# A change to a kernel

A Trainium2 kernel in Tile for eight cores. Each change is traced through the code before it is run; then its result is given, and at the end why.

## The inputs

From the reference program:

~~~python
kernel_name = 'mk_adj_ffn_d1_adj_r2_d6138a'
_drawn_inputs = setup_float32
def setup_float32(seed: int=0):
    np.random.seed(seed)
    _w = jnp.asarray
    def _rec_inputs():
        import jax
        import jax.numpy as jnp
        _gk = jax.random.key(0)
        x = -0.0005207 + 1.001 * jax.random.normal(jax.random.fold_in(_gk, 1), (4096, 128), jnp.float32)
        _w = (1.0 + jnp.arange(4096, dtype=jnp.float32)) ** (-0.5)
        _w = _w / _w.mean()
        _pij = jnp.clip(0.000976562 * _w[:, None] * _w[None, :], 0.0, 1.0)
        _a = jax.random.uniform(jax.random.fold_in(_gk, 2), (4096, 4096)) < _pij
        _a = jnp.logical_or(_a, jnp.swapaxes(_a, -1, -2))
        _a = jnp.logical_or(_a, jnp.eye(4096, dtype=bool))
        _af = _a.astype(jnp.float32)
        _af = _af * jax.random.uniform(jax.random.fold_in(_gk, 3), (4096, 4096), jnp.float32, 0.05, 2.05)
        adj = _af
        return (x, adj)
    x, adj = _rec_inputs()
    def _L0_gnn_setup():
        import jax, jax.numpy as jnp
        import numpy as np
        N = 4096
        D = 128
        CUTOFF = 1.0
        MU = 1.0
        SIGMA = 0.5
        def sensitivity(r, mu, sigma):
            return jnp.exp(-(1.0 / r - 1.0 / mu) ** 2 / (2.0 * sigma * sigma))
        key = jax.random.key(0)
        k_z, k_d, k_w = jax.random.split(key, 3)
        z = jax.random.normal(k_z, (N, D), dtype=jnp.float32)
        dist_matrix = jax.random.uniform(k_d, (N, N), dtype=jnp.float32) * 2.0 + 0.05
        W = jax.random.normal(k_w, (D, D), dtype=jnp.float32)
        B = jnp.zeros((D,), dtype=jnp.float32)
        return {'z': z, 'dist_matrix': dist_matrix, 'W': W, 'B': B}
    _L0_gnn_all = _L0_gnn_setup()
    _L0_gnn_in = {k: v for k, v in _L0_gnn_all.items() if k in ('W', 'B')}
    del _L0_gnn_all
    def _L0_ffn_setup():
        import jax, jax.numpy as jnp
        import numpy as np
        N_EXPERTS = 8
        TOP_K = 2
        key = jax.random.key(0)
        ks = jax.random.split(key, 5)
        B, T, C, E, H = (8, 1024, 128, 8, 341)
        scale = 1.0 / np.sqrt(C)
        return {'x': jax.random.normal(ks[0], (B, T, C), dtype=jnp.float32), 'router_w': jax.random.normal(ks[1], (E, C), dtype=jnp.float32) * scale, 'w1': jax.random.normal(ks[2], (E, H, C), dtype=jnp.float32) * scale, 'w2': jax.random.normal(ks[3], (E, C, H), dtype=jnp.float32) * (1.0 / np.sqrt(H)), 'w3': jax.random.normal(ks[4], (E, H, C), dtype=jnp.float32) * scale}
    _L0_ffn_all = _L0_ffn_setup()
    _L0_ffn_in = {k: v for k, v in _L0_ffn_all.items() if k in ('router_w', 'w1', 'w2', 'w3')}
    del _L0_ffn_all
    return {'x': x, 'adj': adj, 'L0_gnn_W': _L0_gnn_in['W'], 'L0_gnn_B': _L0_gnn_in['B'], 'L0_ffn_router_w': _L0_ffn_in['router_w'], 'L0_ffn_w1': _L0_ffn_in['w1'], 'L0_ffn_w2': _L0_ffn_in['w2'], 'L0_ffn_w3': _L0_ffn_in['w3']}
def setup_float32(seed=0):
    import zlib
    import numpy as np
    out = dict(_drawn_inputs(seed))
    spreads = {'L0_gnn_B': (0.0, 0.418)}
    factors = {}
    for name, (base, spread) in spreads.items():
        noise = np.random.default_rng([zlib.crc32(name.encode()), seed]).standard_normal(out[name].shape)
        drawn = base * np.exp(spread * noise) if base else spread * noise
        out[name] = jnp.asarray(drawn.astype(out[name].dtype))
    for name, factor in factors.items():
        out[name] = (out[name] * factor).astype(out[name].dtype)
    return out
def setup_inputs():
    return {k: jnp.asarray(v).astype(jnp.bfloat16) for k, v in setup_float32(0).items()}
~~~

## The kernel

This version passes the check below.

~~~python
import math
import concourse.bass as bass
from concourse import mybir
from concourse.kernels.custom_comms.operand import DstId, remote_transfer
from concourse.libnrt import PhysicalAddress, get_dma_mask_from_physical, logical_to_physical_core_id
from concourse.masks import make_identity
A = mybir.ActivationFunctionType
O = mybir.AluOpType
X = mybir.AxisListType.X
BF = mybir.dt.bfloat16
F16 = mybir.dt.float16
F32 = mybir.dt.float32
I16 = mybir.dt.int16
EG = mybir.EngineType
PSUM = bass.MemoryType.PSUM
GROUPS = [list(range(8))]
E, H, C = 8, 341, 128
HC = (128, 128, 85)
WSLOT = 2 * H + 3 * C
B0 = 1.0 / 18.03125
SUM = 8.5
LO_BITS = float(0x3D80)
BIG = 1152.0
BELOW1 = 1.0 - 2.0**-9
PE_SUM = (0, 1, 2)
SIGN = (0, 1, 2)
RT2 = math.sqrt(2.0)
GC = math.sqrt(math.pi) / 2
UNITS = [
    (0, 0, 512),
    (0, 512, 512),
    (0, 1024, 1024),
    (0, 2048, 2048),
    (1, 0, 2048),
    (1, 2048, 2048),
    (2, 0, 2048),
    (2, 2048, 2048),
    (3, 0, 2048),
    (3, 2048, 1024),
    (3, 3072, 1024),
]
NU = len(UNITS)
def input_shard_spec():
    m = ("core_a", "core_b", "hbm")
    return {
        "adj": (m, None),
        "x": (m, None),
        "L0_ffn_w1": (m, None, None),
        "L0_ffn_w2": (m, None, None),
        "L0_ffn_w3": (m, None, None),
    }
def kernel(tc, ins, outs):
    nc = tc.nc
    x, adj = ins["x"], ins["adj"]
    out = outs[0]
    V, S, G, T = nc.vector, nc.scalar, nc.gpsimd, nc.tensor
    with (
        tc.sbuf_pool(name="const", bufs=1) as cp,
        tc.sbuf_pool(name="adj", bufs=6) as ap,
        tc.sbuf_pool(name="work", bufs=3) as wp,
        tc.sbuf_pool(name="small", bufs=2) as sp,
        tc.tile_pool(name="psum", bufs=1, space=PSUM) as pp,
        tc.tile_pool(name="dram", bufs=1, space=bass.MemoryType.DRAM) as dp,
    ):
        def bank(nm, tag="t"):
            return pp.tile([128, 512], F32, name=nm, tag=tag, bufs={"t": 5, "acc": 2, "misc": 1}[tag])
        man = tc.manual_schedule(engines={EG.PE, EG.Activation, EG.DVE, EG.Pool})
        man.__enter__()
        xt = cp.tile([128, 4, C], BF, name="xt")
        adj4 = adj[:, :].rearrange("(p b) j -> b p j", b=4)
        rt = {}
        def load(u):
            b, c0, n = UNITS[u]
            rt[u] = ap.tile([128, n], BF, name=f"r{u}", tag="r")
            nc.sync.dma_start(out=rt[u][:], in_=adj4[b, :, c0 : c0 + n])
        load(0)
        nc.sync.dma_start(out=xt[:], in_=x[:, :].rearrange("(b p) f -> p b f", p=128))
        wg = cp.tile([128, C], BF, name="wg")
        S.dma_start(out=wg[:], in_=ins["L0_gnn_W"][:, :])
        bg = cp.tile([128, C], BF, name="bg")
        S.dma_start(out=bg[:], in_=ins["L0_gnn_B"][:].unsqueeze(0).to_broadcast([128, C]))
        w1 = cp.tile([128, 3, C], BF, name="w1")
        w3 = cp.tile([128, 3, C], BF, name="w3")
        w2 = cp.tile([128, H], BF, name="w2")
        rw = cp.tile([8, C], BF, name="rw")
        for u in range(1, 5):
            load(u)
        for wt, nm in ((w1, "L0_ffn_w1"), (w3, "L0_ffn_w3")):
            nc.sync.dma_start(out=wt[:, 0:2, :], in_=ins[nm][0, 0:256, :].rearrange("(k p) c -> p k c", p=128))
            nc.sync.dma_start(out=wt[0:85, 2, :], in_=ins[nm][0, 256:341, :])
        nc.sync.dma_start(out=w2[:], in_=ins["L0_ffn_w2"][0, :, :])
        nc.sync.dma_start(out=rw[:], in_=ins["L0_ffn_router_w"][:, :])
        xr = cp.tile([128, 4, C], BF, name="xr")
        nc.sync.dma_start(out=xr[:], in_=x[:, :].rearrange("(p b) f -> p b f", b=4))
        for u in range(5, NU):
            load(u)
        ident = cp.tile([128, 128], BF, name="ident")
        make_identity(nc, ident[:])
        identf = cp.tile([128, 128], F16, name="identf")
        G.tensor_copy(identf[:], ident[:])
        cen = cp.tile([128, 128], BF, name="cen")
        V.tensor_scalar(out=cen[:], in0=ident[:], scalar1=-1.0 / C, scalar2=None, op0=O.add)
        zeros = cp.tile([128, 512], BF, name="zeros")
        V.memset(zeros[:], 0.0)
        sumt = cp.tile([128, 1], F32, name="sumt")
        G.memset(sumt[:], SUM)
        identm = cp.tile([128, 128], BF, name="identm")
        V.tensor_scalar(out=identm[:], in0=ident[:], scalar1=-BIG / 2, scalar2=None, op0=O.mult)
        ident85 = cp.tile([128, 128], BF, name="ident85")
        V.tensor_scalar(out=ident85[:], in0=ident[:], scalar1=SUM, scalar2=None, op0=O.mult)
        mhalf = cp.tile([128, 4], F32, name="mhalf")
        G.memset(mhalf[:], -0.5)
        half = cp.tile([128, 8], F32, name="half")
        G.memset(half[:], 0.5)
        epst = cp.tile([128, 1], F32, name="epst")
        G.memset(epst[:], 1e-5)
        warm = cp.tile([128, 1], F32, name="warm")
        S.activation(warm[:], epst[:], A.Derivative_Erf)
        mine = cp.tile([128, 4, C], BF, name="mine")
        msg = cp.tile([128, 8, 4, C], BF, name="msg")
        wmine = cp.tile([128, WSLOT], BF, name="wmine")
        wall = cp.tile([128, 8, WSLOT], BF, name="wall")
        allo = cp.tile([128, 8, 4, C], BF, name="allo")
        G.memset(wmine[:, 2 * H + 2 * C :], 0.0)
        G.memset(allo[:].rearrange("p r b f -> p (r b f)").bitcast(F32), 0.0)
        ccm = tc.collective(replica_groups=GROUPS, shared_outs=[msg[:], wall[:], allo[:]], sems=4)
        cc = ccm.__enter__()
        mv = cp.tile([128, 4, 2], F32, name="mv")
        ve1 = cp.tile([128, 4], F32, name="ve1")
        rs1 = cp.tile([128, 4], F32, name="rs1")
        wc = cp.tile([128, C], BF, name="wc")
        xtT = cp.tile([128, 512], BF, name="xtT")
        mraw = cp.tile([128, 4, C], BF, name="mraw")
        def message():
            sts = [cp.tile([128, V.BN_STATS_DIM], F32, name=f"st{b}") for b in range(4)]
            for b in range(4):
                V.bn_stats(out=sts[b][:], in_=xt[:, b, :])
            for b in range(4):
                V.bn_aggr(out=mv[:, b, :], in_=sts[b][:])
            G.tensor_scalar(out=ve1[:], in0=mv[:, :, 1], scalar1=1.0, scalar2=1e-5, op0=O.mult, op1=O.add)
            G.tensor_tensor(out=rs1[:], in0=ve1[:], in1=mhalf[:], op=O.pow)
            warm_pe(3)
            wcp = bank("wcp", "misc")
            T.matmul(wcp[:, 0:C], cen[:], wg[:], start=True, stop=True)
            S.copy(wc[:], wcp[:, 0:C])
            xp = bank("xp")
            xpb = xp[:].bitcast(BF)[:, 0:512]
            for b in range(4):
                T.transpose(xpb[:, b * 128 : (b + 1) * 128], xt[:, b, :], ident[:])
            S.copy(xtT[:], xpb)
            warm_pe(2)
            mp = bank("mp")
            for b in range(4):
                T.matmul(mp[:, b * C : (b + 1) * C], xtT[:, b * 128 : (b + 1) * 128], wc[:], start=True, stop=True)
            return mp
        def message_act(mp):
            for b in range(4):
                S.activation(mraw[:, b, :], mp[:, b * C : (b + 1) * C], A.Copy, scale=rs1[:, b : b + 1])
        def message_out():
            V.tensor_tensor(
                out=mine[:], in0=mraw[:], in1=bg[:].unsqueeze(1).to_broadcast([128, 4, C]), op=O.add
            )
        y0s, ts, gs, ms, y1s = {}, {}, {}, {}, {}
        def st_t(u):
            st_y0(u)
            st_t2(u)
        def st_y0(u):
            b, c0, n = UNITS[u]
            r = rt[u]
            y0s[u] = wp.tile([128, n], BF, name=f"y0_{u}", tag="y0")
            V.tensor_scalar(
                out=y0s[u][:].bitcast(I16), in0=r[:].bitcast(I16), scalar1=LO_BITS, scalar2=-1.0, op0=O.max, op1=O.mult
            )
        def st_t2(u):
            b, c0, n = UNITS[u]
            ts[u] = wp.tile([128, n], F16, name=f"t_{u}", tag="t")
            V.tensor_tensor(out=ts[u][:], in0=rt[u][:], in1=y0s[u][:], op=O.mult)
        def warm_pe(k):
            for _ in range(k):
                w = bank("warm")
                T.matmul(w[:], zeros[:, 0:128], zeros[:], start=True, stop=True)
        def psplit(u):
            n = UNITS[u][2]
            return 0 if u in (1, 2) else n if n < 2048 else 1536 if u == 8 else 1024
        def st_g(u):
            n = UNITS[u][2]
            h = n // 2
            p = psplit(u)
            y1s[u] = wp.tile([128, n], F16, name=f"y1_{u}", tag="y1", bufs=4)
            if u in PE_SUM:
                gs[u] = ts[u]
                for c in range(p, n, 512):
                    q = slice(c, c + 512)
                    G.tensor_tensor(out=y1s[u][:, q], in0=ts[u][:, q], in1=y0s[u][:, q], op=O.mult)
                return
            gs[u] = wp.tile([128, n], F16, name=f"g_{u}", tag="g")
            if u == NU - 1:
                V.tensor_scalar(out=gs[u][:], in0=ts[u][:], scalar1=1.0, scalar2=SUM, op0=O.mult, op1=O.add)
                return
            S.activation(gs[u][:, 0:h], ts[u][:, 0:h], A.Identity, bias=sumt[:])
            G.tensor_scalar(out=gs[u][:, h:n], in0=ts[u][:, h:n], scalar1=1.0, scalar2=SUM, op0=O.mult, op1=O.add)
            if p < n:
                G.tensor_tensor(out=y1s[u][:, p:n], in0=gs[u][:, p:n], in1=y0s[u][:, p:n], op=O.mult)
        def st_y(u):
            n = UNITS[u][2]
            h = psplit(u)
            if h == 0:
                return
            V.tensor_tensor(out=y1s[u][:, 0:h], in0=gs[u][:, 0:h], in1=y0s[u][:, 0:h], op=O.mult)
        def st_m(u):
            n = UNITS[u][2]
            ms[u] = wp.tile([128, n], BF, name=f"m_{u}", tag="m", bufs=4)
            if u in SIGN:
                S.activation(ms[u][:], rt[u][:], A.Sign, bias=-BELOW1)
                return
            V.tensor_scalar(out=ms[u][:], in0=rt[u][:], scalar1=1.0, scalar2=-BIG, op0=O.is_ge, op1=O.mult)
        wTs = {}
        def st_T(u, qs=None):
            b, c0, n = UNITS[u]
            for q in range(n // 512) if qs is None else qs:
                tp = bank(f"tp{u}_{q}")
                for j in range(4):
                    s = slice(q * 512 + j * 128, q * 512 + (j + 1) * 128)
                    d = tp[:, j * 128 : (j + 1) * 128]
                    T.matmul(d, y1s[u][:, s], identf[:], start=True, stop=False)
                    if u in PE_SUM:
                        T.matmul(d, y0s[u][:, s], ident85[:], start=False, stop=False)
                    T.matmul(d, ms[u][:, s], identm[:] if u in SIGN else ident[:], start=False, stop=True)
                wT = cp.tile([128, 512], BF, name=f"wT{u}_{q}")
                S.activation(
                    wT[:], tp[:], A.Derivative_Erf, bias=RT2 * (B0 * BIG / 2 - 1.0) if u in SIGN else -RT2, scale=-B0 * RT2
                )
                wTs[b, c0 // 512 + q] = wT
        def st_main(u):
            b, c0, n = UNITS[u]
            for q in range(n // 512):
                main(b, c0 // 512 + q)
        accs = {}
        def main(b, k):
            if k == 0:
                accs[b] = bank(f"acc{b}", "acc")
            for j in range(4):
                T.matmul(
                    accs[b][:, 0:C], wTs[b, k][:, j * 128 : (j + 1) * 128], msg[:, k, j, :],
                    start=k == 0 and j == 0, stop=k == 7 and j == 3,
                )
        x2 = cp.tile([128, 4, C], F32, name="x2")
        xn = cp.tile([128, 4, C], BF, name="xn")
        xT = cp.tile([128, 4, 128], BF, name="xT")
        lg = cp.tile([128, 4, 8], F32, name="lg")
        rwT = cp.tile([128, 8], BF, name="rwT")
        mv2, rs2 = {}, {}
        def ln2a(b):
            V.scalar_tensor_tensor(
                out=x2[:, b, :], in0=accs[b][:, 0:C], scalar=GC, in1=xr[:, b, :], op0=O.mult, op1=O.add
            )
            st = sp.tile([128, V.BN_STATS_DIM], F32, tag="st")
            V.bn_stats(out=st[:], in_=x2[:, b, :])
            mv2[b] = cp.tile([128, 2], F32, name=f"mv2_{b}")
            V.bn_aggr(out=mv2[b][:], in_=st[:])
            ve = sp.tile([128, 1], F32, tag="ve")
            G.tensor_scalar(out=ve[:], in0=mv2[b][:, 1:2], scalar1=1.0, scalar2=1e-5, op0=O.mult, op1=O.add)
            rs2[b] = cp.tile([128, 1], F32, name=f"rs2_{b}")
            G.tensor_tensor(out=rs2[b][:], in0=ve[:], in1=mhalf[:, 0:1], op=O.pow)
        def ln2b(b):
            V.tensor_scalar(
                out=xn[:, b, :], in0=x2[:, b, :], scalar1=mv2[b][:, 0:1], scalar2=rs2[b][:], op0=O.subtract, op1=O.mult
            )
        tbs = {}
        def tr(b, evac=True):
            tbs[b] = bank(f"xnT{b}", "misc" if b < 2 else "t")
            tbb = tbs[b][:].bitcast(BF)[:, 0:128]
            T.transpose(tbb, xn[:, b, :], ident[:])
            if evac:
                trc(b)
        def trc(b):
            S.copy(xT[:, b, :], tbs[b][:].bitcast(BF)[:, 0:128])
        def lgp(b):
            T.matmul(tbs[b][:, 256:264], xT[:, b, :], rwT[:], start=True, stop=True)
        def lgc(b):
            V.tensor_copy(lg[:, b, :], tbs[b][:, 256:264])
        gates = cp.tile([128, 4, 8], BF, name="gates")
        sh = [128, 2, 8]
        def gate(g, by_erf):
            bs = slice(2 * g, 2 * g + 2)
            def t(nm, shape=sh):
                return cp.tile(shape, F32, name=f"{nm}_{g}")
            top, d, mk, ex, ge = t("top"), t("d"), t("mk"), t("ex"), t("ge")
            zs, ss, dn, rd = (t(nm, [128, 2]) for nm in ("zs", "ss", "dn", "rd"))
            if by_erf:
                z = t("z")
                for b in range(2):
                    V.max(out=top[:, b, :], in_=lg[:, 2 * g + b, :])
                    V.tensor_tensor(
                        out=d[:, b, :], in0=top[:, b, 0:1].to_broadcast([128, 8]), in1=lg[:, 2 * g + b, :], op=O.subtract
                    )
                    G.tensor_tensor(out=z[:, b, :], in0=d[:, b, :], in1=half[:], op=O.pow)
                    yield
            else:
                for b in range(2):
                    V.max(out=top[:, b, :], in_=lg[:, 2 * g + b, :])
                V.tensor_tensor(out=d[:], in0=lg[:, bs, :], in1=top[:, :, 0:1].to_broadcast(sh), op=O.subtract)
                th = t("th")
                yield
                S.activation(th[:], d[:], A.Tanh, scale=0.5)
            V.tensor_tensor(out=mk[:], in0=lg[:, bs, :], in1=top[:, :, 1:2].to_broadcast(sh), op=O.is_ge)
            yield
            if by_erf:
                S.activation(ex[:], z[:], A.Derivative_Erf)
            else:
                den, rec = t("den"), t("rec")
                V.tensor_scalar(out=den[:], in0=th[:], scalar1=-1.0, scalar2=1.0, op0=O.mult, op1=O.add)
                yield
                V.reciprocal(rec[:], den[:])
                yield
                V.scalar_tensor_tensor(out=ex[:], in0=th[:], scalar=1.0, in1=rec[:], op0=O.add, op1=O.mult)
            yield
            V.tensor_tensor(out=ge[:], in0=ex[:], in1=mk[:], op=O.mult)
            V.tensor_reduce(out=zs[:], in_=ex[:], axis=X, op=O.add)
            yield
            V.tensor_reduce(out=ss[:], in_=ge[:], axis=X, op=O.add)
            yield
            V.scalar_tensor_tensor(out=dn[:], in0=zs[:], scalar=1e-9, in1=ss[:], op0=O.mult, op1=O.add)
            yield
            V.reciprocal(rd[:], dn[:])
            yield
            V.tensor_tensor(out=gates[:, bs, :], in0=ge[:], in1=rd[:].unsqueeze(2).to_broadcast(sh), op=O.mult)
        fin = cp.tile([128, 4, C], BF, name="fin")
        XG, H1, SL, HH, Y = {}, {}, {}, {}, {}
        def xtg(g):
            return xT[:, 2 * g : 2 * g + 2, :].rearrange("p b f -> p (b f)")
        gbs = {}
        def gate_dma(g):
            gd = dp.tile([2, 128, E], BF, name=f"gd{g}")
            nc.sync.dma_start(out=gd[:].rearrange("b p e -> p b e"), in_=gates[:, 2 * g : 2 * g + 2, :])
            gbs[g] = cp.tile([128, 256 * E], BF, name=f"gb{g}")
            nc.sync.dma_start(
                out=gbs[g][:], in_=gd[:].rearrange("b p e -> (b p e)").unsqueeze(0).to_broadcast([128, 256 * E])
            )
        def m_gate_pool(g, q):
            XG[g, q] = wp.tile([128, 2, 256], BF, name=f"xg{g}_{q}", tag="xg", bufs=5)
            G.tensor_tensor(
                out=XG[g, q][:], in0=gbs[g][:].rearrange("p (t e) -> p e t", e=E)[:, 2 * q : 2 * q + 2, :],
                in1=xtg(g).unsqueeze(1).to_broadcast([128, 2, 256]), op=O.mult,
            )
        def m_gate(g, q):
            gp = bank(f"gp{g}_{q}", "misc")
            for e in range(2):
                for b in range(2):
                    o = (e * 2 + b) * 128
                    T.matmul(
                        gp[:, o : o + 128],
                        gates[:, 2 * g + b, 2 * q + e : 2 * q + e + 1].to_broadcast([128, 128]),
                        ident[:], start=True, stop=True,
                    )
            XG[g, q] = wp.tile([128, 2, 256], BF, name=f"xg{g}_{q}", tag="xg", bufs=5)
            V.tensor_tensor(
                out=XG[g, q][:], in0=gp[:].rearrange("p (e t) -> p e t", e=2),
                in1=xtg(g).unsqueeze(1).to_broadcast([128, 2, 256]), op=O.mult,
            )
        def m_h1_pe(g, i):
            q, k = divmod(i, 3)
            n, o = HC[k], k * 128
            h1 = bank(f"h1_{g}_{i}")
            for e in range(2):
                T.matmul(
                    h1[0:n, e * 256 : (e + 1) * 256], wall[:, 2 * q + e, o : o + n], xtg(g), start=True, stop=True
                )
            H1[g, i] = h1
        def m_h1(g, i):
            m_h1_pe(g, i)
            m_h1_act(g, i)
        def m_h1_act(g, i):
            n = HC[i % 3]
            h1 = H1[g, i]
            s = wp.tile([128, 512], BF, name=f"s_{g}_{i}", tag="s", bufs=5)
            S.activation(s[0:n, :], h1[0:n, :], A.Silu)
            SL[g, i] = s
        def m_h3(g, i):
            q, k = divmod(i, 3)
            n, o = HC[k], H + k * 128
            h3 = bank(f"h3_{g}_{i}")
            for e in range(2):
                T.matmul(
                    h3[0:n, e * 256 : (e + 1) * 256], wall[:, 2 * q + e, o : o + n], XG[g, q][:, e, :],
                    start=True, stop=True,
                )
            h = wp.tile([128, 512], BF, name=f"h_{g}_{i}", tag="h")
            V.tensor_tensor(out=h[0:n, :], in0=h3[0:n, :], in1=SL[g, i][0:n, :], op=O.mult)
            HH[g, i] = h
        def m_w2(g, i):
            q, k = divmod(i, 3)
            n = HC[k]
            if i == 0:
                Y[g] = bank(f"y{g}", "acc")
                T.matmul(Y[g][:, 0:256], zeros[0:1, 0:128], zeros[0:1, 0:256], start=True, stop=False, skip_group_check=True)
            for e in range(2):
                for b in range(2):
                    T.matmul(
                        Y[g][:, b * C : (b + 1) * C], HH[g, i][0:n, e * 256 + b * 128 : e * 256 + (b + 1) * 128],
                        wall[0:n, 2 * q + e, 2 * H + k * C : 2 * H + (k + 1) * C],
                        start=False, stop=i == 11 and e == 1, skip_group_check=True,
                    )
        def m_out(g):
            bs = slice(2 * g, 2 * g + 2)
            V.tensor_tensor(
                out=fin[:, bs, :], in0=Y[g][:, 0:256].rearrange("p (b f) -> p b f", b=2), in1=x2[:, bs, :], op=O.add
            )
        def weights():
            for wt, o in ((w1, 0), (w3, H)):
                tp = bank("wtp")
                tpb = tp[:].bitcast(BF)
                for k, n in enumerate(HC):
                    T.transpose(tpb[:, k * 128 : k * 128 + n], wt[0:n, k, :], ident[0:n, 0:n])
                S.copy(wmine[:, o : o + H], tpb[:, 0:H])
            tp = bank("wtp2")
            tpb = tp[:].bitcast(BF)[:, 0:384].rearrange("p (k c) -> p k c", k=3)
            for k, n in enumerate(HC):
                T.transpose(tpb[0:n, k, :], w2[:, k * 128 : k * 128 + n], ident[:])
            w2o = wmine[:, 2 * H :].rearrange("p (k c) -> p k c", k=3)
            S.copy(w2o[:, 0:2, :], tpb[:, 0:2, :])
            S.copy(w2o[0:85, 2, :], tpb[0:85, 2, :])
            rp = bank("rp", "misc")
            rpb = rp[:].bitcast(BF)[:, 0:8]
            T.transpose(rpb, rw[:], ident[0:8, 0:8])
            S.copy(rwT[:], rpb)
        def bcast(dst, src, sem):
            inc = cc.remote_dma_broadcast_einops(dst, src, remote_sem=sem, repeat="R p f -> S p R f")
            cc.wait_inc(sem, inc, acquire=[dst])
        def to_rank0(b0, nb, sem):
            for arm in tc.SwitchCoreId([EG.Pool], n=256):
                first = arm.logical - arm.logical % 8
                phys = [logical_to_physical_core_id(first + r, arm.node_id_4, trn_type="TRN2") for r in range(8)]
                rank = phys.index(arm.pa.phys)
                masks = [get_dma_mask_from_physical(p, phys[0]) for p in phys]
                if rank == 0:
                    cc.wait_inc(sem, sum(m.bit_count() for m in masks[1:]), acquire=[allo[:, 1:8, b0 : b0 + nb, :]])
                else:
                    to = PhysicalAddress.from_phys(phys[0])
                    cc.remote_dma_fused(
                        [
                            remote_transfer(
                                dst_ids=[DstId(rid=to.rid, pnc=to.pnc)], dma_engine_mask=masks[rank],
                                remote_sem=sem.sem, src=fin[:, b0 : b0 + nb, :], dst=allo[:, rank, b0 : b0 + nb, :],
                            )
                        ]
                    )
        outv = out[:, :].rearrange("(c p b) f -> p c b f", p=128, b=4)
        def store(b0, nb, eng):
            bs = slice(b0, b0 + nb)
            nc.sync.dma_start(out=outv[:, 0, bs, :], in_=fin[:, bs, :])
            nc.sync.dma_start(out=outv[:, 1:4, bs, :], in_=allo[:, 1:4, bs, :])
            eng.dma_start(out=outv[:, 4:8, bs, :], in_=allo[:, 4:8, bs, :])
        st_t(0)
        st_g(0)
        mp = message()
        st_m(0)
        st_m(1)
        st_t(1)
        st_y(0)
        warm_pe(1)
        st_g(1)
        st_y0(2)
        message_act(mp)
        st_T(0)
        warm_pe(2)
        st_t2(2)
        st_m(2)
        st_g(2)
        message_out()
        bcast(msg[:].rearrange("p r b f -> p r (b f)"), mine[:].rearrange("p b f -> p (b f)"), cc.sems[0])
        st_T(1)
        warm_pe(3)
        gA = gate(0, True)
        for u in range(3, NU):
            st_y0(u)
            st_y(u - 1)
            st_t2(u)
            st_g(u)
            st_m(u)
            if u == 10:
                trc(1)
                lgp(1)
                lgc(1)
                next(gA)
            st_T(u - 1)
            if u == 10:
                st_y(NU - 1)
                st_T(NU - 1)
            if u == 3:
                weights()
            if u == 4:
                bcast(wall[:], wmine[:], cc.sems[1])
            if u == 9:
                lgc(0)
                ln2b(1)
                tr(1, False)
                next(gA)
            for v in {4: (0, 1, 2)}.get(u, (u - 2,) if u > 4 else ()):
                st_main(v)
            if u == 6:
                ln2a(0)
            if u == 7:
                ln2b(0)
                tr(0)
            if u == 8:
                lgp(0)
                ln2a(1)
        ln2a(2)
        next(gA)
        next(gA)
        st_main(NU - 2)
        for i in range(3):
            m_h1_pe(0, i)
        for _ in gA:
            pass
        for i in range(3):
            m_h1_act(0, i)
        gate_dma(0)
        ln2b(2)
        m_gate(0, 0)
        st_main(NU - 1)
        tr(2)
        ln2a(3)
        m_gate_pool(0, 2)
        m_gate_pool(0, 3)
        gB = gate(1, False)
        for g in range(2):
            for i in range(12):
                if g == 0 and i == 4:
                    lgc(3)
                if g == 0 and i >= 4:
                    next(gB, None)
                    next(gB, None)
                m_h3(g, i)
                if g == 0 and i >= 4:
                    next(gB, None)
                    next(gB, None)
                if g == 0 and i == 7:
                    for _ in gB:
                        pass
                    gate_dma(1)
                    for q in range(1, 4):
                        m_gate_pool(1, q)
                if i + 3 < 12:
                    m_h1(g, i + 3)
                elif g == 0:
                    m_h1(1, i + 3 - 12)
                if g == 0 and i == 0:
                    lgp(2)
                if g == 0 and i == 1:
                    lgc(2)
                    ln2b(3)
                if g == 0 and i == 2:
                    tr(3)
                if g == 0 and i == 3:
                    lgp(3)
                if g == 0 and i == 10:
                    m_gate(1, 0)
                if g == 0 and i == 1:
                    m_gate(0, 1)
                if i >= 1:
                    m_w2(g, i - 1)
                elif g == 1:
                    m_w2(0, 11)
                    m_out(0)
                if g == 1 and i == 1:
                    to_rank0(0, 2, cc.sems[2])
                    store(0, 2, nc.sync)
        m_w2(1, 11)
        m_out(1)
        to_rank0(2, 2, cc.sems[3])
        store(2, 2, S)
        man.__exit__(None, None, None)
        ccm.__exit__(None, None, None)
~~~

## The check

Each version is built for the chip and then run in the instruction-level simulator with its race detector on. The run must end, and the outputs must be finite and agree with the reference within bounds. A version can fail by a data race, a semaphore race, a deadlock, NaN or inf, wrong values, a read of memory that it has not written, or a refusal by the build. The simulator fills memory that was never written with NaN and refuses most reads of bytes that still belong to an earlier tile. Tile gives a tile its slot at its first write; tiles of one tag take their slots in the order in which the code first writes them, while other ready work may be reordered; a deadlock over slots is found when the kernel is built. The race detector takes semaphore waits and drains, with what follows from them, as order. Queue order serves between TensorE's matmuls and transposes, except in the row-tile case below; on another engine it does not order a compute instruction's write after an earlier compute instruction's read, whatever the distance. It also counts as data races, when nothing orders them, two engines on one PSUM bank and 32-partition quadrant, reads included; two matmuls from different row tiles of one tiling mode into one bank and quadrant; and two Pool instructions in which different Q7 cores both read or both write the same 16 partitions, the cores being counted from each operand's start partition. A wait on an engine's compute instruction covers its earlier compute instructions. Most reads of SBUF or PSUM bytes last written under another tensor's name are refused, padding included.

## Change 1, to the kernel above

~~~diff
--- before.py
+++ after.py
@@ -266,6 +266,14 @@
             V.tensor_scalar(
                 out=xn[:, b, :], in0=x2[:, b, :], scalar1=mv2[b][:, 0:1], scalar2=rs2[b][:], op0=O.subtract, op1=O.mult
             )
+        def ln2b_pool(b):
+            nm = sp.tile([128, 1], F32, tag="nm")
+            G.tensor_scalar(
+                out=nm[:], in0=mv2[b][:, 0:1], scalar1=rs2[b][:], scalar2=-1.0, op0=O.mult, op1=O.mult
+            )
+            G.tensor_scalar(
+                out=xn[:, b, :], in0=x2[:, b, :], scalar1=rs2[b][:], scalar2=nm[:], op0=O.mult, op1=O.add
+            )
         tbs = {}
         def tr(b, evac=True):
             tbs[b] = bank(f"xnT{b}", "misc" if b < 2 else "t")
@@ -281,39 +289,23 @@
             V.tensor_copy(lg[:, b, :], tbs[b][:, 256:264])
         gates = cp.tile([128, 4, 8], BF, name="gates")
         sh = [128, 2, 8]
-        def gate(g, by_erf):
+        def gate(g):
             bs = slice(2 * g, 2 * g + 2)
             def t(nm, shape=sh):
                 return cp.tile(shape, F32, name=f"{nm}_{g}")
             top, d, mk, ex, ge = t("top"), t("d"), t("mk"), t("ex"), t("ge")
             zs, ss, dn, rd = (t(nm, [128, 2]) for nm in ("zs", "ss", "dn", "rd"))
-            if by_erf:
-                z = t("z")
-                for b in range(2):
-                    V.max(out=top[:, b, :], in_=lg[:, 2 * g + b, :])
-                    V.tensor_tensor(
-                        out=d[:, b, :], in0=top[:, b, 0:1].to_broadcast([128, 8]), in1=lg[:, 2 * g + b, :], op=O.subtract
-                    )
-                    G.tensor_tensor(out=z[:, b, :], in0=d[:, b, :], in1=half[:], op=O.pow)
-                    yield
-            else:
-                for b in range(2):
-                    V.max(out=top[:, b, :], in_=lg[:, 2 * g + b, :])
-                V.tensor_tensor(out=d[:], in0=lg[:, bs, :], in1=top[:, :, 0:1].to_broadcast(sh), op=O.subtract)
-                th = t("th")
+            z = t("z")
+            for b in range(2):
+                V.max(out=top[:, b, :], in_=lg[:, 2 * g + b, :])
+                V.tensor_tensor(
+                    out=d[:, b, :], in0=top[:, b, 0:1].to_broadcast([128, 8]), in1=lg[:, 2 * g + b, :], op=O.subtract
+                )
+                G.tensor_tensor(out=z[:, b, :], in0=d[:, b, :], in1=half[:], op=O.pow)
                 yield
-                S.activation(th[:], d[:], A.Tanh, scale=0.5)
             V.tensor_tensor(out=mk[:], in0=lg[:, bs, :], in1=top[:, :, 1:2].to_broadcast(sh), op=O.is_ge)
             yield
-            if by_erf:
-                S.activation(ex[:], z[:], A.Derivative_Erf)
-            else:
-                den, rec = t("den"), t("rec")
-                V.tensor_scalar(out=den[:], in0=th[:], scalar1=-1.0, scalar2=1.0, op0=O.mult, op1=O.add)
-                yield
-                V.reciprocal(rec[:], den[:])
-                yield
-                V.scalar_tensor_tensor(out=ex[:], in0=th[:], scalar=1.0, in1=rec[:], op0=O.add, op1=O.mult)
+            S.activation(ex[:], z[:], A.Derivative_Erf)
             yield
             V.tensor_tensor(out=ge[:], in0=ex[:], in1=mk[:], op=O.mult)
             V.tensor_reduce(out=zs[:], in_=ex[:], axis=X, op=O.add)
@@ -325,8 +317,32 @@
             V.reciprocal(rd[:], dn[:])
             yield
             V.tensor_tensor(out=gates[:, bs, :], in0=ge[:], in1=rd[:].unsqueeze(2).to_broadcast(sh), op=O.mult)
+        def gate_pool(g):
+            bs = slice(2 * g, 2 * g + 2)
+            def t(nm, shape=sh):
+                return cp.tile(shape, F32, name=f"{nm}_{g}")
+            top, d, mk, ex, ge = t("top"), t("d"), t("mk"), t("ex"), t("ge")
+            th, num, den = t("th"), t("num"), t("den")
+            zs, ss, ze, dn = (t(nm, [128, 2]) for nm in ("zs", "ss", "ze", "dn"))
+            V.max(out=top[:, 0, :], in_=lg[:, 2 * g, :])
+            yield
+            V.max(out=top[:, 1, :], in_=lg[:, 2 * g + 1, :])
+            G.tensor_tensor(out=d[:], in0=lg[:, bs, :], in1=top[:, :, 0:1].to_broadcast(sh), op=O.subtract)
+            yield
+            V.tensor_tensor(out=mk[:], in0=lg[:, bs, :], in1=top[:, :, 1:2].to_broadcast(sh), op=O.is_ge)
+            S.activation(th[:], d[:], A.Tanh, scale=0.5)
+            G.tensor_scalar(out=den[:], in0=th[:], scalar1=-1.0, scalar2=1.0, op0=O.mult, op1=O.add)
+            G.tensor_scalar(out=num[:], in0=th[:], scalar1=1.0, scalar2=1.0, op0=O.mult, op1=O.add)
+            G.tensor_tensor(out=ex[:], in0=num[:], in1=den[:], op=O.divide)
+            G.tensor_tensor(out=ge[:], in0=ex[:], in1=mk[:], op=O.mult)
+            yield
+            V.tensor_reduce(out=zs[:], in_=ex[:], axis=X, op=O.add)
+            V.tensor_reduce(out=ss[:], in_=ge[:], axis=X, op=O.add)
+            G.tensor_scalar(out=ze[:], in0=zs[:], scalar1=1e-9, scalar2=0.0, op0=O.mult, op1=O.add)
+            G.tensor_tensor(out=dn[:], in0=ze[:], in1=ss[:], op=O.add)
+            G.tensor_tensor(out=gates[:, bs, :], in0=ge[:], in1=dn[:].unsqueeze(2).to_broadcast(sh), op=O.divide)
         fin = cp.tile([128, 4, C], BF, name="fin")
-        XG, H1, SL, HH, Y = {}, {}, {}, {}, {}
+        XG, H1, H3, SL, HH, Y = {}, {}, {}, {}, {}, {}
         def xtg(g):
             return xT[:, 2 * g : 2 * g + 2, :].rearrange("p b f -> p (b f)")
         gbs = {}
@@ -343,7 +359,7 @@
                 out=XG[g, q][:], in0=gbs[g][:].rearrange("p (t e) -> p e t", e=E)[:, 2 * q : 2 * q + 2, :],
                 in1=xtg(g).unsqueeze(1).to_broadcast([128, 2, 256]), op=O.mult,
             )
-        def m_gate(g, q):
+        def m_gate(g, q, by_act=False):
             gp = bank(f"gp{g}_{q}", "misc")
             for e in range(2):
                 for b in range(2):
@@ -354,8 +370,12 @@
                         ident[:], start=True, stop=True,
                     )
             XG[g, q] = wp.tile([128, 2, 256], BF, name=f"xg{g}_{q}", tag="xg", bufs=5)
+            src = gp
+            if by_act:
+                src = wp.tile([128, 512], BF, name=f"gs{g}_{q}", tag="gs", bufs=1)
+                S.copy(src[:], gp[:])
             V.tensor_tensor(
-                out=XG[g, q][:], in0=gp[:].rearrange("p (e t) -> p e t", e=2),
+                out=XG[g, q][:], in0=src[:].rearrange("p (e t) -> p e t", e=2),
                 in1=xtg(g).unsqueeze(1).to_broadcast([128, 2, 256]), op=O.mult,
             )
         def m_h1_pe(g, i):
@@ -385,6 +405,10 @@
                     h3[0:n, e * 256 : (e + 1) * 256], wall[:, 2 * q + e, o : o + n], XG[g, q][:, e, :],
                     start=True, stop=True,
                 )
+            H3[g, i] = h3
+        def m_mul(g, i):
+            n = HC[i % 3]
+            h3 = H3[g, i]
             h = wp.tile([128, 512], BF, name=f"h_{g}_{i}", tag="h")
             V.tensor_tensor(out=h[0:n, :], in0=h3[0:n, :], in1=SL[g, i][0:n, :], op=O.mult)
             HH[g, i] = h
@@ -471,7 +495,7 @@
         bcast(msg[:].rearrange("p r b f -> p r (b f)"), mine[:].rearrange("p b f -> p (b f)"), cc.sems[0])
         st_T(1)
         warm_pe(3)
-        gA = gate(0, True)
+        gA = gate(0)
         for u in range(3, NU):
             st_y0(u)
             st_y(u - 1)
@@ -479,23 +503,27 @@
             st_g(u)
             st_m(u)
             if u == 10:
-                trc(1)
-                lgp(1)
                 lgc(1)
                 next(gA)
-            st_T(u - 1)
+            if u == 9:
+                st_T(8, (0, 1))
+                lgc(0)
+                ln2b(1)
+                tr(1)
+                next(gA)
+                st_T(8, (2, 3))
+                lgp(1)
+            else:
+                st_T(u - 1)
             if u == 10:
                 st_y(NU - 1)
+                next(gA)
+                next(gA)
                 st_T(NU - 1)
             if u == 3:
                 weights()
             if u == 4:
                 bcast(wall[:], wmine[:], cc.sems[1])
-            if u == 9:
-                lgc(0)
-                ln2b(1)
-                tr(1, False)
-                next(gA)
             for v in {4: (0, 1, 2)}.get(u, (u - 2,) if u > 4 else ()):
                 st_main(v)
             if u == 6:
@@ -507,66 +535,60 @@
                 lgp(0)
                 ln2a(1)
         ln2a(2)
-        next(gA)
-        next(gA)
-        st_main(NU - 2)
-        for i in range(3):
-            m_h1_pe(0, i)
+        ln2b_pool(2)
         for _ in gA:
             pass
+        gate_dma(0)
+        st_main(NU - 2)
+        m_gate(0, 0)
         for i in range(3):
-            m_h1_act(0, i)
-        gate_dma(0)
-        ln2b(2)
-        m_gate(0, 0)
+            m_h1(0, i)
+        m_h3(0, 0)
+        m_h3(0, 1)
         st_main(NU - 1)
         tr(2)
-        ln2a(3)
-        m_gate_pool(0, 2)
-        m_gate_pool(0, 3)
-        gB = gate(1, False)
-        for g in range(2):
-            for i in range(12):
-                if g == 0 and i == 4:
-                    lgc(3)
-                if g == 0 and i >= 4:
-                    next(gB, None)
-                    next(gB, None)
-                m_h3(g, i)
-                if g == 0 and i >= 4:
-                    next(gB, None)
-                    next(gB, None)
-                if g == 0 and i == 7:
-                    for _ in gB:
-                        pass
-                    gate_dma(1)
-                    for q in range(1, 4):
-                        m_gate_pool(1, q)
-                if i + 3 < 12:
-                    m_h1(g, i + 3)
-                elif g == 0:
-                    m_h1(1, i + 3 - 12)
-                if g == 0 and i == 0:
-                    lgp(2)
-                if g == 0 and i == 1:
-                    lgc(2)
-                    ln2b(3)
-                if g == 0 and i == 2:
-                    tr(3)
-                if g == 0 and i == 3:
-                    lgp(3)
-                if g == 0 and i == 10:
-                    m_gate(1, 0)
-                if g == 0 and i == 1:
-                    m_gate(0, 1)
-                if i >= 1:
-                    m_w2(g, i - 1)
-                elif g == 1:
-                    m_w2(0, 11)
-                    m_out(0)
-                if g == 1 and i == 1:
-                    to_rank0(0, 2, cc.sems[2])
-                    store(0, 2, nc.sync)
+        gB = gate_pool(1)
+        steps = [(g, i) for g in range(2) for i in range(12)]
+        for n, (g, i) in enumerate(steps):
+            m_mul(g, i)
+            if 0 < n < 23:
+                m_h3(*steps[n + 1])
+            if n == 0:
+                ln2a(3)
+                ln2b_pool(3)
+                m_gate_pool(0, 2)
+                m_gate_pool(0, 3)
+                m_gate(0, 1, True)
+            if n + 3 < 24:
+                m_h1(*steps[n + 3])
+            if n == 0:
+                lgp(2)
+            if n == 1:
+                lgc(2)
+                next(gB)
+                tr(3)
+            if n == 2:
+                lgp(3)
+            if n == 3:
+                lgc(3)
+                next(gB)
+            if n == 4:
+                next(gB)
+            if n == 6:
+                for _ in gB:
+                    pass
+                gate_dma(1)
+                for q in range(1, 4):
+                    m_gate_pool(1, q)
+            if n == 9:
+                m_gate(1, 0)
+            if n >= 1:
+                m_w2(*steps[n - 1])
+            if n == 12:
+                m_out(0)
+            if n == 13:
+                to_rank0(0, 2, cc.sems[2])
+                store(0, 2, nc.sync)
         m_w2(1, 11)
         m_out(1)
         to_rank0(2, 2, cc.sems[3])
~~~

### Trace

1. Hunks in order.
 - `ln2b_pool`: new tag `nm` in `sp`; of its two Pool ops the second writes `xn[:, b, :]`.
 - `gate` loses its tanh arm.
 - `gate_pool` is new: tiles `num_1`, `den_1`, `ze_1` and others, Pool `O.divide`.
 - `H3` dict is added; `m_h3` is split into `m_h3` and `m_mul`.
 - `m_gate` gains `by_act`, with a `gs` tile (`wp`, bufs=1) filled from PSUM by `S.copy`.
 - Loop u=9/10: `st_T(8)` is halved around `tr(1)`; `lgp(1)` moves to u=9; two `next(gA)` calls move to u=10.
 - The tail is rewritten as 24 steps over PSUM tags `t` (5), `acc` (2), `misc` (1) and work tags `xg`, `s`, `h`.

2. `ln2b_pool` arithmetic and operands. `nm = mean * rs2 * -1`, then `x2 * rs2 + nm`, which equals `(x2 - mean) * rs2`. All operands are in SBUF, so Pool touches no PSUM. The two pointer scalars `rs2[b][:]` and `nm[:]` are both F32. `mv2[b]` and `rs2[b]` are written in `ln2a(b)`, called just before for b=2 and b=3. `nm` is used twice with bufs=2, so no slot is reused.

3. Does `gate(0)` still run whole and in a legal order? Its yields are b=0, b=1, mk, ex, ge/zs, ss, dn, rd. At u=9, `lgc(0)` precedes the first `next`, which reads `lg[:, 0, :]`. At u=10, `lgc(1)` precedes the second. The two calls after `st_y(NU - 1)` issue `mk` and the `Derivative_Erf` on `z`, whose halves Pool wrote in the first two steps. `for _ in gA` finishes `gates[:, 0:2]` ahead of `gate_dma(0)` and `m_gate(0, 0)`.

4. `gate_pool(1)` values. d = lg - top is at most 0, th = tanh(d/2) lies in [-1, 0], and den = 1 - th lies in [1, 2], so the divide meets no zero. (1+th)/(1-th) = exp(d), as before. `dn = 1e-9*zs + ss`, and ss is at least 1 because the top entry contributes 1. NaN is excluded here. All sources are SBUF (`lg` was copied by `lgc`).
 Order: the n=1 `next` follows `lgc(2)`; the n=3 one follows `lgc(3)`, whose `top[:, 1]` and `d` then read `lg[:, 3]`; n=4 makes mk to ge; n=6 makes the gates, then `gate_dma(1)`. Every tile is written before it is read.
 The Trainium skill does not say whether Pool accepts divide. The passing code runs `O.pow` through the same `G.tensor_tensor`, though that alone does not prove divide; some doubt stays.

5. Misc bank (one slot), after `wcp` and `rp`: xnT0, xnT1, gp0_0, gp0_1, gp1_0. `tr(1)` at u=9 needs xnT0 free; its last reader `lgc(0)` is issued three lines earlier. gp0_0 needs xnT1 free; `lgc(1)` ran at u=10. gp0_1 at n=0 needs the DVE multiply of `m_gate(0, 0)`, issued earlier. gp1_0 at n=9 needs the `S.copy` of n=0. Each wait points back in code order, so no cycle forms.

6. Does the split of `st_T(8)` lose anything? `(0, 1)` then `(2, 3)` covers the four 512-column pieces of unit 8; `st_main(8)` runs at u=10. `ln2b(1)` waits for `rs2[1]` from u=8. `tr(1)` now copies into `xT[:, 1]` itself, and `lgp(1)` follows it.

7. Acc banks: acc2 and acc3 are the last pair. Y[0] opens in `m_w2(0, 0)` at n=1; `ln2a(2)` already read acc2. Y[1] opens at n=13; `ln2a(3)` read acc3 at n=0. The group closes at `m_w2(0, 11)`, n=12, just before `m_out(0)` in the same step. `to_rank0(0, 2, ...)` comes at n=13, after `fin[:, 0:2]` is written.

8. `t` banks (five), suspected of deadlock since xnT2 and xnT3 sit among h1/h3. Order: h1_0, h1_1, h1_2, h3_0, h3_1, xnT2, h1_3, h3_2, h1_4, xnT3, h3_3, h1_5, h3_4, h1_6, h3_5, h1_7.
 Taking slots round: xnT2 waits for Silu 0; h1_3 for Silu 1; h3_2 for Silu 2; h1_4 (n=1) for `m_mul(0, 0)` of n=0; xnT3 (n=1) for `m_mul(0, 1)` at the top of n=1; h3_3 (n=2) for `lgc(2)` of n=1; h3_4 (n=3) for `m_mul` 2; h3_5 (n=4) for `lgc(3)` of n=3; h1_7 (n=4) for `m_mul` 3.
 Middle, n=10: h3 of step 11 follows h1 of step 10, freed by its Silu. Last: h3 of step 23 at n=22 finds earlier tiles consumed. All backward.

9. Coverage: h3 steps 0 and 1 before the loop, then n=1..22 gives steps 2..23. h1: 0..2 before, n=0..20 gives 3..23. `m_mul`: 0..23. `m_w2`: 0..22 in the loop, 23 after it. None is missing or doubled.

10. `xg` slots (5): order (0,0), (0,2), (0,3), (0,1), (1,1), (1,2), (1,3), (1,0). At n=6, (1,2) and (1,3) need two freed. XG(0,0) serves h3 0..2 and XG(0,1) serves h3 3..5, all issued by n=4, so two are free. (1,0) at n=9 can take XG(0,2), whose last h3, step 8, was issued at n=7.
 Under strict rotation, (1,0) would wait for h3 step 11 at n=10. That matmul needs a bank freed by Silu 10 and needs XG(0,3), neither of which depends on the blocked DVE instruction; Silu 10 reuses the `s` slot of step 5, already multiplied. No cycle under either rule.

11. Readers against writers: `m_h3(0, 3)` at n=2 has XG(0,1) from n=0; `m_h3(1, 0)` at n=11 has XG(1,0) from n=9. `m_h1(1, 0)` at n=9 reads `xT[:, 2:4]`, filled by `tr(2)` and by `tr(3)` at n=1. `s` (5): step 5 reuses step 0 at n=2. `h` (3): h at n reuses n-3, whose `m_w2` was issued at n-2. `gs` is written over all 512 columns before its read; rows beyond 85 are never read, since `[0:n]` is kept.

12. Space: const about 94.4 KB, adj 24576, work 83968 including the new 1024 of `gs`, small negligible: about 203 KB against about 212,800 bytes usable, so the margin is about 9.7 KB.

13. Races: every new access is to a Tile-tracked tile, Tile supplies the semaphores, and all new Pool operands start at partition 0, so core shares agree. PSUM readers of `gp` are now ACT or DVE, ordered by bank after PE.

14. Weighing. No certain or schedule-dependent fault was found. The riskiest new access is the `t` bank chain around xnT2/xnT3, closed by `lgc(2)` at n=1 and `lgc(3)` at n=3 preceding the reuses. Residual doubt is Pool divide legality. The forecast is that the version passes.

Verdict before the run: it passes the check (chance of passing: 84 in 100).

### Result

The version was refused by the build.

~~~text
AssertionError: tensor_tensor on nc.gpsimd: divide with in0 dt.float32, in1 dt.float32 and out dt.float32 has no Pool-engine datapath: with a floating-point out the Pool engine runs only pow, or add, subtract and mult on floating-point inputs (neuron-cc: NCC_IBIR766 "the Pool engine only supports pow/add/subtract/mult for float TensorTensor", or NCC_IXCG966 / NCC_IXCG083 when in0 is a 32- or 64-bit integer); use nc.vector.tensor_tensor
~~~

## Trying a fix

The message refuses a `tensor_tensor` on `nc.gpsimd` with `divide`, both inputs and the output `dt.float32`. For a floating-point output Pool's `tensor_tensor` has only pow, add, subtract and mult. The change's `gate_pool` brings it about: at n=4 it issues `ex = num / den`, all F32 tiles. The old gate used `V.reciprocal`. Step 4 of the trace left this legality as a doubt. The same slip stands in the last line of `gate_pool`, where `ge` is divided by `dn` into the BF tile `gates`. A repair has to supply both quotients with accepted operations. Raising `den` and `dn` to the power -1 on Pool and multiplying does so, and keeps the work on the engine the change chose; `V.reciprocal` would also do.

~~~diff
--- before.py
+++ after.py
@@ -113,4 +113,6 @@
         half = cp.tile([128, 8], F32, name="half")
         G.memset(half[:], 0.5)
+        mone = cp.tile([128, 2, 8], F32, name="mone")
+        G.memset(mone[:], -1.0)
         epst = cp.tile([128, 1], F32, name="epst")
         G.memset(epst[:], 1e-5)
@@ -323,6 +325,6 @@
                 return cp.tile(shape, F32, name=f"{nm}_{g}")
             top, d, mk, ex, ge = t("top"), t("d"), t("mk"), t("ex"), t("ge")
-            th, num, den = t("th"), t("num"), t("den")
-            zs, ss, ze, dn = (t(nm, [128, 2]) for nm in ("zs", "ss", "ze", "dn"))
+            th, num, den, rec = t("th"), t("num"), t("den"), t("rec")
+            zs, ss, ze, dn, rd = (t(nm, [128, 2]) for nm in ("zs", "ss", "ze", "dn", "rd"))
             V.max(out=top[:, 0, :], in_=lg[:, 2 * g, :])
             yield
@@ -334,5 +336,6 @@
             G.tensor_scalar(out=den[:], in0=th[:], scalar1=-1.0, scalar2=1.0, op0=O.mult, op1=O.add)
             G.tensor_scalar(out=num[:], in0=th[:], scalar1=1.0, scalar2=1.0, op0=O.mult, op1=O.add)
-            G.tensor_tensor(out=ex[:], in0=num[:], in1=den[:], op=O.divide)
+            G.tensor_tensor(out=rec[:], in0=den[:], in1=mone[:], op=O.pow)
+            G.tensor_tensor(out=ex[:], in0=num[:], in1=rec[:], op=O.mult)
             G.tensor_tensor(out=ge[:], in0=ex[:], in1=mk[:], op=O.mult)
             yield
@@ -341,5 +344,6 @@
             G.tensor_scalar(out=ze[:], in0=zs[:], scalar1=1e-9, scalar2=0.0, op0=O.mult, op1=O.add)
             G.tensor_tensor(out=dn[:], in0=ze[:], in1=ss[:], op=O.add)
-            G.tensor_tensor(out=gates[:, bs, :], in0=ge[:], in1=dn[:].unsqueeze(2).to_broadcast(sh), op=O.divide)
+            G.tensor_tensor(out=rd[:], in0=dn[:], in1=mone[:, :, 0], op=O.pow)
+            G.tensor_tensor(out=gates[:, bs, :], in0=ge[:], in1=rd[:].unsqueeze(2).to_broadcast(sh), op=O.mult)
         fin = cp.tile([128, 4, C], BF, name="fin")
         XG, H1, H3, SL, HH, Y = {}, {}, {}, {}, {}, {}
~~~

Both divides become pow and mult, which the message allows. `den` lies in [1, 2] and `dn` is at least 1, so the power -1 stays finite. The three new tiles hold 64, 64 and 8 bytes per partition, small against the margin of about 10 KB. Every wait the patch adds points back in code order. The refusal stopped the build before slot allocation, so a deadlock or a race in the rewritten tail could still show; the bank order looks sound. Chance of passing: 85 in 100.

The patched version passed the check.

The patched version passed the whole check, so both replaced divides and the rewritten tail hold there; it was not run on a chip. The patch cures the fault for the check, since `gate_pool` now holds no Pool divide. It keeps the quotients on Pool and the change's step order, and costs three small tiles and three more Pool instructions: the `G.memset` of `mone`, and one more in place of each divide. The `gates` hunk was not tested alone.

## Why change 1 failed

The deciding rule is the message's: with a floating-point output, a Pool `tensor_tensor` runs pow, or add, subtract and mult on floating-point inputs, and nothing else. The kernel before the change kept to it. Its own Pool `tensor_tensor` calls are all mult or pow, and both arms of its gate took the reciprocal on the Vector engine. The `gates` divide breaks the same rule, but no run shows it refused alone.

On a chip. The build refuses this version, so no program exists and nothing reaches a chip.

The trace in hindsight. Step 4 went wrong. It raised the legality of Pool divide, leaned on `G.tensor_tensor` running `O.pow`, and left the doubt open; step 14 still forecast a pass. Acceptance of pow on Pool says nothing about divide. The printed code held a warning: the removed tanh arm took `V.reciprocal(rec[:], den[:])` and multiplied, the kept `gate` does the same with `rd`, and no `G.` call in the passing kernel uses divide. An operator new to that engine deserved to rank first, ahead of the `t` bank chain that step 14 called the riskiest new access. The patched version passed with that chain unchanged.

Step 5 has a small slip: `lgc(0)` stands two lines before `tr(1)`, not three. The direction of the wait is unaffected.

To carry over. When arithmetic moves from the Vector engine to Pool, check each operator against what Pool's `tensor_tensor` runs for floating-point outputs: pow, add, subtract and mult, but not divide. An operator with no precedent on that engine in the passing code is the first risk to weigh.
